# A change to a kernel

A Trainium2 kernel in raw Bass. Each change is traced through the code before it is run; then its result is given, and at the end why.

## The inputs

From the reference program:

~~~python
kernel_name = 'mk_adj_resnorm_d2_adj_r2_ce7e87'
~~~

The reference program's inputs, by name, type and shape:

~~~text
x: float32 [128, 128, 512]
adj: float32 [128, 128, 128]
L0_gnn_Wq: float32 [512, 512]
L0_gnn_Wk: float32 [512, 512]
L0_gnn_Wv: float32 [512, 512]
L0_gnn_Wo: float32 [512, 512]
L1_gnn_router_w: float32 [512, 4]
L1_gnn_router_b: float32 [4]
L1_gnn_expert_w: float32 [4, 512, 512]
L1_gnn_bn_gamma: float32 [4, 512]
L1_gnn_bn_beta: float32 [4, 512]
~~~

## The kernel

This version passes the check below. Parts that the changes do not touch are left out, as marked.

~~~python
from contextlib import ExitStack
import concourse.bass as bass
from concourse import mybir
F32 = mybir.dt.float32
F32R = mybir.dt.float32r
U32 = mybir.dt.uint32
ALU = mybir.AluOpType
ACT = mybir.ActivationFunctionType
AX_X = mybir.AxisListType.X
P = 128
HEADS = 16
EPS = 1e-5
BIG = 3.0e38
UNROLL = 4
KEPT_EVERY = UNROLL
SPAN = 4 * UNROLL
GROUP = 4
def passes(hi_a, lo_a, hi_b, lo_b):
    return ((hi_a, hi_b), (hi_a, lo_b), (lo_a, hi_b))
def is_kept(s):
    return s % KEPT_EVERY == KEPT_EVERY - 1 or s % SPAN == SPAN - 2
def kept_tile(kept, more_kept, s, quad, span):
    if s % SPAN == SPAN - 2:
        return more_kept[:, bass.ds(span, 1), :].rearrange("p a n -> p (a n)")
    return kept[:, bass.ds(quad, 1), :].rearrange("p a n -> p (a n)")
def attention_phase(nc, io, W_hi, W_lo, w_stage, expert_w_in, ident, ones, g_x1, adj_t, hand_over, kept, pair,
                    x1_dram, B, D):
    C = D // P
    HD = D // HEADS
    HC = P // HD
    HALF_SCALE = 0.5 * float(D) ** -0.5
    GN, HALF_N = GROUP * P, GROUP * P // 2
    UNITS = 2 * C // GROUP
    E = len(expert_w_in)
    HEAD_UNITS = 4 * C + UNITS
    TAIL = 2 * UNROLL
    Q, K, V, O = range(4)
    def columns(half):
        return slice(0, GN) if half is None else slice(half * HALF_N, (half + 1) * HALF_N)
    TAIL_UNITS = [(n, 0) for n in range(UNITS, 2 * C)] + [(n, 1) for n in range(UNITS, 2 * C)]
    TAIL_COUNTS = (2, 2, 2, 3, 3, 0, 0, 0)
    def units_so_far(t):
        if t < B - TAIL:
            return HEAD_UNITS + UNITS * t
        return HEAD_UNITS + UNITS * (B - TAIL) + sum(TAIL_COUNTS[:t - (B - TAIL)])
    def units_of_step(t, s, g, last):
        if not last:
            first = (s + 1) % UNROLL * UNITS
            par = (g + 1 + (s + 1) // UNROLL) % 2
            return [(HEAD_UNITS + UNITS * t + k, first + k, None, par) for k in range(UNITS)]
        m = units_so_far(t) - units_so_far(B - TAIL)
        return [(units_so_far(B - TAIL) + m + k, *TAIL_UNITS[m + k], 1)
                for k in range(TAIL_COUNTS[t - (B - TAIL)])]
    e_hi_done, e_lo_done, g_x1_in, g_adj_in, ones_done, x1_out, y_ps, ps_y, router, router_in, zeroed = hand_over
    with ExitStack() as ctx:
        def sb(name, shape, dt=F32):
            return ctx.enter_context(nc.sbuf_tensor(name, shape, dt))
        def sem(name):
            return ctx.enter_context(nc.semaphore(name))
        def heads_wide(at):
            return kept[:, at:at + C, :].rearrange("p a n -> p (a n)")
        neg_s, probs, probs_t = heads_wide(0), heads_wide(C), heads_wide(2 * C)
        x_nat, v_sb, x1 = kept[:, 12:16], kept[:, 16:20], kept[:, 20:24]
        xt_stage = kept[:, 24:28]
        res = kept[:, 28:30]
        adj_nat = kept[:, 30].rearrange("p (u n) -> p u n", u=UNROLL)
        qk = [(g_x1, w_stage[:, 0]), pair]
        expert_staged = [w_stage[:, 0], w_stage[:, 1], w_stage[:, 0], kept[:, 0:C]]
        staged = [w_stage[:, 0], w_stage[:, 1], x1, kept[:, 2 * C:3 * C]]
        def small(at, n):
            return kept[:, 31, at:at + n]
        xt_hi = sb("xt_hi", [P, 2, C, GN], F32R)
        xt_lo = sb("xt_lo", [P, 2, C, GN], F32R)
        o_hi = sb("o_hi", [P, C, P], F32R)
        o_lo = sb("o_lo", [P, C, P], F32R)
        neg_max = small(0 * HEADS, HEADS)
        row_sum = small(1 * HEADS, HEADS)
        abs_max = small(2 * HEADS, HEADS)
        inv_sum = small(3 * HEADS, HEADS)
        row_scale = small(4 * HEADS, HEADS)
        stats = sb("stats", [P, 2, 6])
        mean_var = sb("mean_var", [P, 2, 2])
        var_eps = sb("var_eps", [P, 2])
        rstd = small(5 * HEADS, 2)
        minus_half = small(6 * HEADS, 1)
# ... lines 86 to 91 stand in the diff
        x_in = [sem(f"x_in{i}") for i in range(UNROLL)]
        adj_in = [sem(f"adj_in{i}") for i in range(UNROLL)]
        xt_hi_done, xt_lo_done = sem("xt_hi_done"), sem("xt_lo_done")
        qk_ps = sem("qk_ps")
        qk_done = [sem("qk_even_done"), sem("qk_odd_done")]
        v_ps, v_done = sem("v_ps"), sem("v_done")
        s_ps, min_done, abs_done = sem("s_ps"), sem("min_done"), sem("abs_done")
        exp_done, inv_done, scale_done = sem("exp_done"), sem("inv_done"), sem("scale_done")
        probs_done, pt_ps = sem("probs_done"), sem("pt_ps")
        pt_even, pt_odd = sem("pt_even"), sem("pt_odd")
        pv_ps, o_hi_done, o_lo_done, wo_ps = sem("pv_ps"), sem("o_hi_done"), sem("o_lo_done"), sem("wo_ps")
        res_done, stats_done, mv_done, ve_done = sem("res_done"), sem("stats_done"), sem("mv_done"), sem("ve_done")
        rstd_done, x1_done = sem("rstd_done"), sem("x1_done")
        const_done = sem("const_done")
        minima_begun, xt_turn = sem("minima_begun"), sem("xt_turn")
        stats_go = sem("stats_go")
        LAST = B - TAIL
        def for_steps(eng, body):
            with eng.Fori(0, LAST // TAIL) as i:
                for s in range(TAIL):
                    body(i * TAIL + s, s % UNROLL, i * 2 + s // UNROLL, s // UNROLL, False)
            for s in range(TAIL):
                body(LAST + s, s % UNROLL, (LAST + s) // UNROLL, s // UNROLL, True)
        def exists(step, last, ahead):
            return not last or step + ahead < B
        def place_of(t, k, last):
            return (units_so_far(t) + k) % 2 if last else k % 2
        block = ctx.enter_context(nc.Block())
        @block.sync
        def _(sp):
            def load_first_xt(half):
                at = columns(half)
                sp.dma_start(xt_stage[:, :, at], io["x_t"][0][:, :, at]).then_inc(xt_first[half], 16)
            def load_xt(group):
                sp.dma_start(xt_stage[:, :, :], io["x_t"][group]).then_inc(xt_in, 16)
            def load_w(n):
                sp.dma_start(staged[n], io["w"][n]).then_inc(w_in[n], 16)
            load_first_xt(0)
            load_w(Q)
            load_w(K)
            load_first_xt(1)
            sp.dma_start(adj_nat[:, 0], io["adj"][0]).then_inc(adj_in[0], 16)
            for n in (V, O):
                load_w(n)
            sp.wait_ge(xt_lo_done, 2)
            load_xt(1)
            for s in range(1, UNROLL):
                sp.dma_start(adj_nat[:, s], io["adj"][s]).then_inc(adj_in[s], 16)
            for s in range(UNROLL):
                sp.dma_start(x_nat[:, s], io["x"][s]).then_inc(x_in[s], 16)
            def load_expert_w(e, freed, count):
                sp.wait_ge(freed, count)
                sp.dma_start(expert_staged[e], io["expert_w"][e].rearrange("(c p) k -> p c k", p=P))\
                  .then_inc(expert_w_in[e], 16)
            def body(t, s, i, g, last):
                if s == 0 and not last:
                    sp.wait_ge(xt_lo_done, i * 2 + 4)
                    load_xt(i + 2)
                if exists(t, last, UNROLL):
                    sp.wait_ge(min_done, HEADS * (t + 1))
                    sp.dma_start(adj_nat[:, s], io["adj"][t + UNROLL]).then_inc(adj_in[s], 16)
                    sp.wait_ge(res_done, t + 2)
                    sp.dma_start(x_nat[:, s], io["x"][t + UNROLL]).then_inc(x_in[s], 16)
                if last and t == B - 2:
                    load_expert_w(2, e_lo_done, 1)
                    sp.wait_ge(exp_done, HEADS * B)
                    load_expert_w(3, abs_done, C * B)
                sp.wait_ge(x1_done, t + 1)
                sp.dma_start(x1_dram[i][:, s], x1[:, s]).then_inc(x1_out[s], 16)
                if last and t == B - 7:
                    sp.dma_start(router[:, 0:C * E].rearrange("p (c e) -> p c e", c=C),
                                 io["router_w"].rearrange("(c p) e -> p c e", p=P)).then_inc(router_in, 16)
                    sp.dma_start(router[0:1, C * E:C * E + E], io["router_b"].unsqueeze(0)).then_inc(router_in, 16)
                if last and t == B - 6:
                    load_expert_w(0, s_ps, B - 4)
                    load_expert_w(1, w_lo_done, 2)
                if last and t == B - UNROLL:
                    for n in range(UNROLL):
                        sp.wait_ge(x1_out[n], 32)
                        sp.dma_start(g_x1[:, n], x1_dram[0][:, n]).then_inc(g_x1_in[n], 16)
                        sp.dma_start(adj_t[:, n, 0:P], io["adj_t"][n]).then_inc(g_adj_in[n], 16)
            for_steps(sp, body)
        @block.tensor
        def _(pe):
            def qk_unit(u, half, par, b):
                c, which, at = u % C, u // C, columns(half)
                dst = bank[b][:, at]
                todo = [(w, x, k) for w, x in passes(W_hi, W_lo, xt_hi, xt_lo) for k in range(C)]
                for m, (w, x, k) in enumerate(todo):
                    mm = pe.matmul(dst, w[:, which, k, c * P:(c + 1) * P], x[:, par, k, at],
                                   start=m == 0, stop=m == len(todo) - 1)
                mm.then_inc(qk_ps, 1)
            def v_parts(par, j, b):
                todo = [(x, w, k) for x, w in passes(xt_hi, xt_lo, W_hi, W_lo) for k in range(C)]
                for m, (x, w, k) in enumerate(todo):
                    mm = pe.matmul(bank[b][:, :], x[:, par, k, j * P:(j + 1) * P], w[:, V, k, :],
                                   start=m == 0, stop=m == len(todo) - 1)
                    if m == len(todo) - 1:
                        mm.then_inc(v_ps, 1)
                    yield
            def scores(par, j):
                for c in range(C):
                    for r in range(HC):
                        rows = slice(r * HD, (r + 1) * HD)
                        mm = pe.matmul(bank[r][:, c * P:(c + 1) * P],
                                       qk[par][Q][rows, c, j * P:(j + 1) * P],
                                       qk[par][K][rows, c, j * P:(j + 1) * P], start=True, stop=True)
                mm.then_inc(s_ps, 1)
            for n in range(2 * C):
                if n == 0:
                    pe.wait_ge(xt_lo_done, 1)
                if n % C == 0:
                    pe.wait_ge(w_lo_done, n // C + 1)
                if n >= 2:
                    pe.wait_ge(qk_done[n % 2], n // 2)
                qk_unit(n, 0, 0, BANK_B - n % 2)
            for done in qk_done:
                pe.wait_ge(done, C)
            scores(0, 0)
            pe.wait_ge(w_lo_done, 3)
            for s in range(2):
                for _ in v_parts(0, s, BANK_B - s):
                    pass
            pe.wait_ge(xt_lo_done, 2)
            for n in range(2 * C, HEAD_UNITS):
                if n < 2 * C + 2:
                    pe.wait_ge(v_done, n - 2 * C + 1)
                else:
                    pe.wait_ge(qk_done[n % 2], n // 2)
                if n < 4 * C:
                    qk_unit(n - 2 * C, 1, 0, BANK_B - n % 2)
                else:
                    if n == 4 * C:
                        pe.wait_ge(xt_lo_done, 4)
                    qk_unit(n - 4 * C, None, 1, BANK_B - n % 2)
            pe.wait_ge(const_done, 3)
            def first_products(n, two):
                pe.wait_ge(g_x1_in[n], 16)
                pe.wait_ge(g_adj_in[n], 16)
                pe.wait_ge(ones_done, 2)
                for c in range(C):
                    at = c % 2 * (P + 1)
                    mm = pe.matmul(two[c // 2][:, at:at + P + 1], g_x1[:, n, c * P:(c + 1) * P], adj_t[:, n, 0:P + 1],
                                   start=True, stop=True)
                mm.then_inc(y_ps, 1)
            def spin(n, b=BANK_A):
                for m in range(n):
                    pe.matmul(bank[b][:, :], xt_hi[:, 1, 0, 0:P], xt_hi[:, 1, 0, :], start=True, stop=True)
            def body(t, s, i, g, last):
                def transposes(c):
# ... lines 242 to 253 stand in the diff
                                       start=True, stop=True)
                    if c == C - 1:
                        mm.then_inc(pv_ps, 1)
# ... lines 257 to 264 stand in the diff
                pe.wait_ge(v_done, t + 1)
                chain_bound = last and t >= B - 2
                if chain_bound:
                    pe.wait_ge(qk_done[1], units_so_far(B - 1) // 2)
                for c in range(C):
# ... lines 270 to 283 stand in the diff
                    else:
                        pe.wait_ge(qk_done[place], HEAD_UNITS // 2 + t)
                    qk_unit(u, half, par, BANK_B - place)
                units = units_of_step(t, s, g, last)
                if s == UNROLL - 1 and not last:
                    pe.wait_ge(xt_lo_done, i * 2 + 6)
                for k, unit in enumerate(units[:1]):
                    next_unit(*unit, place_of(t, k, last))
                pe.wait_ge(w_lo_done, 4)
                if last and t == B - 1:
                    first_products(0, bank[BANK_A:BANK_B + 1])
                    first_products(1, bank[0:2])
# ... lines 296 to 303 stand in the diff
                                   start=m == 0, stop=m == len(todo) - 1)
                mm.then_inc(wo_ps, 1)
                for k, unit in enumerate(units[1:], 1):
                    next_unit(*unit, place_of(t, k, last))
            for_steps(pe, body)
            spin(16, 2)
        @block.scalar
        def _(act):
            def cut_w(n):
                act.wait_ge(w_in[n], 16)
                nc.scalar.activation(W_hi[:, n], staged[n], ACT.Copy).then_inc(w_hi_done, 1)
            def copy_qk(n, u, half, par):
                c, which, at = u % C, u // C, columns(half)
                act.wait_ge(qk_ps, n + 1)
                nc.scalar.activation(qk[par][which][:, c, at], bank[BANK_B][:, at], ACT.Copy,
                                     scale=HALF_SCALE if which == Q else 1.0).then_inc(qk_done[0], 1)
            def exps(t, heads):
                for h in heads:
                    act.wait_ge(min_done, HEADS * t + h + 1)
                    nc.scalar.activation(probs[:, h * P:(h + 1) * P], neg_s[:, h * P:(h + 1) * P],
                                         ACT.Exp, bias=neg_max[:, h:h + 1], scale=-1.0,
                                         accum_out=row_sum[:, h:h + 1]).then_inc(exp_done, 1)
            def copy_v(t, s, b):
                act.wait_ge(v_ps, t + 1)
                nc.scalar.activation(v_sb[:, s, :], bank[b][:, :], ACT.Copy).then_inc(v_done, 1)
            def cut_expert(e, freed, last_use):
                act.wait_ge(freed, last_use)
                act.wait_ge(expert_w_in[e], 16)
                nc.scalar.activation(W_hi[:, e], expert_staged[e], ACT.Copy).then_inc(e_hi_done, 1)
            cut_w(Q)
            cut_w(K)
            for n in range(8):
                if n == C:
                    act.wait_ge(w_lo_done, 1)
                    cut_w(V)
                if n % 2 == 0:
                    copy_qk(n, n, 0, 0)
            exps(0, range(0, 6))
            copy_v(0, 0, BANK_B)
            exps(0, range(6, 12))
            copy_v(1, 1, BANK_A)
            exps(0, range(12, HEADS))
            for n in range(2 * C, 4 * C, 2):
                copy_qk(n, n - 2 * C, 1, 0)
                if n == 3 * C - 2:
# ... lines 349 to 357 stand in the diff
                                     ACT.Copy).then_inc(o_hi_done, 1)
                if last and t >= B - 3:
                    e = t - (B - 3)
                    cut_expert(e, *((qk_ps, units_so_far(B - 1)) if e < V else (v_ps, B)))
                here = [(unit, k) for k, unit in enumerate(units_of_step(t, s, g, last)) if place_of(t, k, last) == 0]
                if exists(t, last, 1):
                    exps(t + 1, range(0, 3))
                if exists(t, last, 2):
                    copy_v(t + 2, (s + 2) % UNROLL, BANK_WO)
                for late, heads in ((False, range(3, 9)), (True, range(9, HEADS))):
                    if exists(t, last, 1):
                        exps(t + 1, heads)
                    for unit, k in here:
                        if late == (k > 0):
                            copy_qk(*unit)
            for_steps(act, body)
            cut_expert(O, wo_ps, B)
        @block.vector
        def _(dve):
            def cut_w(n):
                dve.wait_ge(w_hi_done, n + 1)
                nc.vector.tensor_tensor(W_lo[:, n], staged[n], W_hi[:, n].bitcast(F32),
                                        ALU.subtract).then_inc(w_lo_done, 1)
            def rest_of_expert(e):
                dve.wait_ge(e_hi_done, e + 1)
                nc.vector.tensor_tensor(W_lo[:, e], expert_staged[e], W_hi[:, e].bitcast(F32),
                                        ALU.subtract).then_inc(e_lo_done, 1)
            def cut_xt(par, half):
                at = columns(half)
                nc.vector.tensor_copy(xt_hi[:, par, :, at], xt_stage[:, :, at]).then_inc(xt_hi_done, 1)
            def copy_qk(n, u, half, par):
                c, which, at = u % C, u // C, columns(half)
                dve.wait_ge(qk_ps, n + 1)
                nc.vector.tensor_scalar(qk[par][which][:, c, at], bank[BANK_A][:, at],
                                        HALF_SCALE if which == Q else 1.0, None, ALU.mult).then_inc(qk_done[1], 1)
            def minima(t, s):
                dve.wait_ge(adj_in[s], (t - s) * 4 + 16)
                dve.sem_inc(minima_begun, 1)
                for h in range(HEADS):
                    c, r = h // HC, h % HC
                    nc.vector.tensor_tensor_reduce(neg_s[:, h * P:(h + 1) * P],
                                                   bank[r][:, c * P:(c + 1) * P], adj_nat[:, s],
                                                   -2.0, BIG, ALU.add, ALU.min,
                                                   neg_max[:, h:h + 1]).then_inc(min_done, 1)
            def largest(t, c):
                dve.wait_ge(min_done, HEADS * t + HC * (c + 1))
                heads = slice(c * HC, (c + 1) * HC)
                nc.vector.tensor_reduce(abs_max[:, heads],
                                        neg_s[:, c * D:(c + 1) * D].rearrange("p (h m) -> p h m", h=HC),
                                        AX_X, ALU.max, apply_absolute_value=True).then_inc(abs_done, 1)
            def inverse(t, c):
                heads = slice(c * HC, (c + 1) * HC)
                dve.wait_ge(exp_done, HEADS * t + HC * (c + 1))
                nc.vector.reciprocal(inv_sum[:, heads], row_sum[:, heads]).then_inc(inv_done, 1)
            def scales(t, c):
                heads = slice(c * HC, (c + 1) * HC)
                dve.wait_ge(inv_done, C * t + c + 1)
                dve.wait_ge(abs_done, C * t + c + 1)
                nc.vector.scalar_tensor_tensor(out=row_scale[:, heads], in0=abs_max[:, heads], scalar=0.0,
                                               in1=inv_sum[:, heads], op0=ALU.is_gt,
                                               op1=ALU.mult).then_inc(scale_done, 1)
            dve.sem_inc(res_done, 1)
            dve.wait_ge(xt_first[0], 16)
            cut_xt(0, 0)
            cut_w(Q)
            cut_w(K)
            dve.wait_ge(xt_first[1], 16)
            cut_xt(0, 1)
            for n in range(8):
                if n == C:
                    cut_w(V)
                if n % 2:
                    copy_qk(n, n, 0, 0)
            dve.wait_ge(xt_in, 16)
            for half in range(2):
                cut_xt(1, half)
            dve.wait_ge(s_ps, 1)
            minima(0, 0)
            for c in range(C):
                largest(0, c)
                inverse(0, c)
                scales(0, c)
            for n in range(2 * C + 1, 4 * C, 2):
                copy_qk(n, n - 2 * C, 1, 0)
                if n == 3 * C - 1:
                    cut_w(O)
# ... lines 444 to 452 stand in the diff
                    dve.wait_ge(v_ps, t + 2)
                    dve.sem_inc(xt_turn, 1)
                    dve.wait_ge(xt_in, i * 16 + 32)
                    for half in range(2):
                        cut_xt(g, half)
                if last and t >= B - 2:
                    rest_of_expert(t - (B - 2))
                dve.wait_ge(o_hi_done, t + 1)
                nc.vector.tensor_tensor(o_lo[:, :, :], bank[BANK_O][:, :].rearrange("p (c n) -> p c n", c=C),
                                        o_hi[:, :, :].bitcast(F32), ALU.subtract).then_inc(o_lo_done, 1)
                if more:
                    dve.wait_ge(s_ps, t + 2)
                    minima(t + 1, (s + 1) % UNROLL)
                    largest(t + 1, 0)
                    inverse(t + 1, 0)
                    scales(t + 1, 0)
                    largest(t + 1, 1)
                    inverse(t + 1, 1)
                    scales(t + 1, 1)
                    largest(t + 1, 2)
                here = [(unit, k) for k, unit in enumerate(units_of_step(t, s, g, last)) if place_of(t, k, last) == 1]
                for unit, k in here:
                    if k == 0:
                        copy_qk(*unit)
                if more:
                    inverse(t + 1, 2)
                    scales(t + 1, 2)
                    largest(t + 1, 3)
                    inverse(t + 1, 3)
                    scales(t + 1, 3)
                if last and t == B - 1:
                    rest_of_expert(V)
                dve.wait_ge(wo_ps, t + 1)
                dve.wait_ge(x_in[s], i * 16 + 16)
                nc.vector.tensor_tensor(res[:, s % 2], bank[BANK_WO][:, :], x_nat[:, s],
                                        ALU.add).then_inc(res_done, 1)
                dve.wait_ge(res_done, t + 2)
                nc.vector.bn_stats(stats[:, s % 2], res[:, s % 2]).then_inc(stats_done, 1)
                dve.wait_ge(stats_done, t + 1)
                dve.sem_inc(stats_go, 1)
                nc.vector.bn_aggr(mean_var[:, s % 2], stats[:, s % 2]).then_inc(mv_done, 1)
                dve.wait_ge(mv_done, t + 1)
                nc.vector.tensor_scalar(var_eps[:, s % 2:s % 2 + 1], mean_var[:, s % 2, 1:2], EPS, None,
# ... lines 496 to 501 stand in the diff
                dve.wait_ge(rstd_done, t + 1)
                dve.wait_ge(x1_out[s], i * 16 + 16)
# ... lines 504 to 511 stand in the diff
            for s in range(UNROLL):
                pool.sem_inc(x1_out[s], 16)
            nc.gpsimd.memset(ones[:, :], 1.0).then_inc(ones_done, 1)
            nc.gpsimd.memset(adj_t[:, :, P:P + 1], 1.0).then_inc(ones_done, 1)
            nc.gpsimd.memset(minus_half[:, :], -0.5).then_inc(const_done, 1)
            nc.gpsimd.memset(ident[:, :], 0.0).then_inc(const_done, 1)
            pool.wait_ge(const_done, 2)
            nc.gpsimd.affine_select(out=ident[:, :], in_=ident[:, :], compare_op=ALU.not_equal, fill=1.0,
                                    base=0, pattern=[[-1, P]], channel_multiplier=1).then_inc(const_done, 1)
            def xt_low(count, par, half):
                at = columns(half)
                pool.wait_ge(xt_hi_done, count)
                nc.gpsimd.tensor_tensor(xt_lo[:, par, :, at], xt_stage[:, :, at], xt_hi[:, par, :, at].bitcast(F32),
                                        ALU.subtract).then_inc(xt_lo_done, 1)
            def normalise(t, c):
                pool.wait_ge(scale_done, C * t + c + 1)
                part = probs[:, c * D:(c + 1) * D].rearrange("p (h m) -> p h m", h=HC)
                by = row_scale[:, c * HC:(c + 1) * HC].unsqueeze(2).to_broadcast([P, HC, P])
                nc.gpsimd.tensor_tensor(part, part, by, ALU.mult).then_inc(probs_done, 1)
            for n in range(4):
                xt_low(n + 1, n // 2, n % 2)
            for c in range(C):
                normalise(0, c)
            def body(t, s, i, g, last):
                if s == 2 and not last:
                    for half in range(2):
                        xt_low(i * 2 + 5 + half, g, half)
                if last and t == B - 2:
                    pool.wait_ge(s_ps, B)
                    for half in pair:
                        nc.gpsimd.memset(half[:, :, :], 0.0).then_inc(zeroed, 1)
                if exists(t, last, 1):
                    normalise(t + 1, 0)
                    normalise(t + 1, 1)
                    normalise(t + 1, 2)
                    normalise(t + 1, 3)
                pool.wait_ge(ve_done, t + 1)
                nc.gpsimd.tensor_tensor(rstd[:, s % 2:s % 2 + 1], var_eps[:, s % 2:s % 2 + 1],
                                        minus_half[:, :], ALU.pow).then_inc(rstd_done, 1)
            for_steps(pool, body)
def expert_phase(nc, io, W_hi, W_lo, w_stage, expert_w_in, ones, expert_row, kept, more_kept, out_sum, out_sq,
                 x1, adj_t, hand_over, x1_dram, y_dram, B, D, E):
    e_hi_done, e_lo_done, x1_in, adj_in, ones_done, x1_out, y_ps, ps_y, router, router_in, zeroed = hand_over
    C = D // P
    HALF = C // 2
    ROUNDS = SPAN // UNROLL
    with ExitStack() as ctx:
        def sb(name, shape, dt=F32):
            return ctx.enter_context(nc.sbuf_tensor(name, shape, dt))
        def sem(name):
            return ctx.enter_context(nc.semaphore(name))
        def y_of(s):
            both = ps_y[s % 2][:, :, 0:HALF * (P + 1)].rearrange("p b (c n) -> p b c n", c=HALF)
            return both[:, :, :, 0:P], both[:, :, :, P:P + 1]
        def halves_of(ring, s):
            return ring[:, s].rearrange("p (b c n) -> p b c n", b=2, c=HALF)
        router_w = router[:, 0:C * E].rearrange("p (c e) -> p c e", c=C)
        router_b = router[0:1, C * E:C * E + E]
        y_hi, y_lo = sb("y_hi", [P, UNROLL, D], F32R), sb("y_lo", [P, UNROLL, D], F32R)
        products = sb("products", [P, 2, E, C])
        part_score = sb("part_score", [P, 2, E])
        scores = sb("scores", [1, 2, 8])
        best = sb("best", [1, 2, 8])
        best_at = sb("best_at", [1, 2, 8], U32)
        out = sb("g_out", [P, UNROLL, D])
        sq = sb("g_sq", [P, 2, D])
        ps_scores = ctx.enter_context(nc.psum_tensor("ps_scores", [P, 2, E], F32))
        ps_o = [ctx.enter_context(nc.psum_tensor(f"ps_o{i}", [P, D], F32)) for i in range(2)]
        out_stored = [sem(f"out_stored{i}") for i in range(UNROLL)]
        y_hi_done, y_lo_done = sem("y_hi_done"), sem("y_lo_done")
        products_done, part_done = sem("products_done"), sem("part_done")
        scores_ps = sem("scores_ps")
        scores_done, best_done, best_at_done = sem("scores_done"), sem("best_done"), sem("best_at_done")
        expert_done = sem("expert_done")
        route_go = sem("route_go")
        out_ps, out_done, sq_done = sem("out_ps"), sem("out_done"), sem("sq_done")
        filled, sum_done, sqsum_done = sem("filled"), sem("acc_sum_done"), sem("acc_sq_done")
        def for_steps(eng, body):
            def rounds(i, last):
                for n in range(ROUNDS):
# ... lines 592 to 621 left out
        def _(pe):
            def y_product(t, s, rnd):
# ... lines 624 to 626 left out
                for c in range(C):
                    dst = ps_y[s % 2][:, c // HALF, c % HALF * (P + 1):(c % HALF + 1) * (P + 1)]
                    mm = pe.matmul(dst, x1[:, s, c * P:(c + 1) * P], adj_t[:, s, 0:P + 1], start=True, stop=True)
                mm.then_inc(y_ps, 1)
# ... lines 631 to 638 left out
            def out_product(t, s, e, after_one_pass):
# ... lines 640 to 644 left out
                for m, (a, w, k) in enumerate(todo):
                    if m == C:
                        after_one_pass()
                    mm = pe.matmul(ps_o[p][:, :], a[:, s, k * P:(k + 1) * P], w[:, k, :],
                                   start=m == 0, stop=m == len(todo) - 1)
                mm.then_inc(out_ps, 1)
# ... lines 651 to 672 left out
        def _(act):
# ... lines 674 to 678 left out
            def body(t, s, i, last, ends, place, span):
# ... lines 680 to 682 left out
                if is_kept(place):
                    dst = kept_tile(kept, more_kept, place, i, span)
                else:
                    act.wait_ge(out_stored[s], stores_ahead(s, place, span) * 16 + 16)
                    act.wait_ge(sum_done, t + 1)
                    dst = out[:, s]
                nc.scalar.activation(dst, ps_o[s % 2][:, :], ACT.Copy).then_inc(out_done, 1)
# ... lines 690 to 762 left out
def norm_phase(nc, io, ident, ones, expert_row, kept, more_kept, out_sum, out_sq, x1_dram, y_dram, out_dram, B, D, E):
    C = D // P
# ... lines 765 to 769 left out
    SUMS = 4
    LOW = slice(32, 64)
    HIGH_LOW = LOW.stop
    with ExitStack() as ctx:
# ... lines 774 to 800 left out
        ps_sums = ctx.enter_context(nc.psum_tensor("ps_sums", [2 * E, D], F32))
        ps_cols = ctx.enter_context(nc.psum_tensor("ps_cols", [P, C, 2 * E], F32))
        ps_z = [ctx.enter_context(nc.psum_tensor(f"ps_z{i}", [P, D], F32)) for i in range(SUMS)]
# ... lines 804 to 857 left out
        def _(pe):
            pe.wait_ge(into_done, 2)
            for w, acc in enumerate((out_sum, out_sq)):
                for e in range(E):
                    n = w * E + e
                    mm = pe.matmul(ps_sums[:, :], sum_into[:, 2 * E - 1 - n:4 * E - 1 - n], acc[:, e, :], start=n == 0, stop=n == 2 * E - 1)
            mm.then_inc(sums_ps, 1)
# ... lines 865 to 867 left out
            for c in range(C):
                mm = pe.transpose(ps_cols[:, c, :], sums_sb[:, c * P:(c + 1) * P], ident[0:2 * E, 0:2 * E])
            mm.then_inc(cols_ps, 1)
            for m in range(18):
                pe.matmul(ps_z[0][:, 0:P], ident[:, :], ident[:, :], start=True, stop=True)
            pe.wait_ge(cols_done, 1)
            pe.transpose(ps_col_t, cols[:, :, :, :].rearrange("p a w n -> p (a w n)"),
                         ident[:, :]).then_inc(col_t_ps, 1)
# ... lines 876 to 879 left out
            for e in range(E):
                if e == E - 1:
                    pe.wait_ge(mul_done, 1)
                for c in range(C):
                    mm = pe.matmul(row_banks[2 * e % 6][:, c * P:(c + 1) * P], mul_from[:, e * C + c, :],
                                   col_t[:, :], start=True, stop=True)
                mm.then_inc(rows_ps, 1)
                if e == E - 1:
                    pe.wait_ge(add_done, 1)
                for c in range(C):
                    mm = pe.matmul(row_banks[(2 * e + 1) % 6][0:HIGH_LOW, c * P:(c + 1) * P],
                                   add_from[:, e * C + c, :, :].rearrange("k h m -> k (h m)"),
                                   col_t[:, :], start=True, stop=True)
                mm.then_inc(rows_ps, 1)
# ... lines 894 to 896 left out
            def body(t, s, i, last):
# ... lines 898 to 900 left out
                dst = ps_z[s % SUMS][:, :]
                pe.matmul(dst, ident[:, :], y_tile(s, i), start=True, stop=False)
                pe.matmul(dst, pick[:, :], add_row[:, bass.ds(e, 1), :].rearrange("p a n -> p (a n)"),
# ... lines 904 to 906 left out
        def _(dve):
# ... lines 908 to 922 left out
            of_mul = [ident[0:HIGH_LOW, at:at + N].unsqueeze(2).to_broadcast([HIGH_LOW, N, P]) for at in (0, LOW.start)]
            nc.vector.tensor_tensor(mul_from[:, :, :], of_mul[0], of_mul[1], ALU.add).then_inc(mul_from_done, 1)
            for h, at in enumerate((N, LOW.start + N)):
                nc.vector.tensor_copy(add_from[:, :, h, :], ident[0:HIGH_LOW, at:at + N].unsqueeze(2)
# ... lines 927 to 1040 left out
def build(nc, io, out_dram, B, D, E):
    C = D // P
    x1_dram = nc.dram_tensor("x1_scratch", [B // UNROLL, P, UNROLL, D], F32, kind="Internal").ap()
    y_dram = nc.dram_tensor("y_scratch", [B // UNROLL, P, KEPT_EVERY - 1, D], F32, kind="Internal").ap()
    with ExitStack() as ctx:
# ... lines 1046 to 1049 left out
        ident = sb("ident", [P, P])
# ... lines 1051 to 1064 left out
        with ExitStack() as cut:
            adj_t = cut.enter_context(nc.sbuf_tensor("adj_t", [P, UNROLL, P + 8], F32))
# ... lines 1067 to 1069 left out
            g_x1 = cut.enter_context(nc.sbuf_tensor("g_x1", [P, UNROLL, D], F32))
            ps_y = [cut.enter_context(nc.psum_tensor(f"ps_y{i}", [P, 2, D], F32)) for i in range(2)]
            hand_over = e_hi_done, e_lo_done, g_x1_in, g_adj_in, ones_done, x1_out, y_ps, ps_y, router, router_in, zeroed
            attention_phase(nc, io, W_hi, W_lo, w_stage, expert_w_in, ident, ones, g_x1, adj_t, hand_over, kept, (out_sum, out_sq),
# ... lines 1074 to 1076 left out
        norm_phase(nc, io, ident, ones, expert_row, kept, more_kept, out_sum, out_sq, x1_dram, y_dram, out_dram, B, D, E)
# ... lines 1078 to 1083 left out
    B, n, D = x.shape
    E = L1_gnn_expert_w.shape[0]
    C = D // P
# ... lines 1087 to 1110 left out
~~~

## The check

Each version is built for the chip and then run in the instruction-level simulator with its race detector on. The run must end, and the outputs must be finite and agree with the reference within bounds. A version can fail by a data race, a semaphore race, a deadlock, NaN or inf, wrong values, a read of memory that it has not written, or a refusal by the build. The simulator fills memory that was never written with NaN and refuses most reads of bytes that still belong to an earlier tile. The race detector takes semaphore waits and drains, with what follows from them, as order. Queue order serves between TensorE's matmuls and transposes, except in the row-tile case below; on another engine it does not order a compute instruction's write after an earlier compute instruction's read, whatever the distance. It also counts as data races, when nothing orders them, two engines on one PSUM bank and 32-partition quadrant, reads included; two matmuls from different row tiles of one tiling mode into one bank and quadrant; and two Pool instructions in which different Q7 cores both read or both write the same 16 partitions, the cores being counted from each operand's start partition. A wait on an engine's compute instruction covers its earlier compute instructions. Most reads of SBUF or PSUM bytes last written under another tensor's name are refused, padding included.

## Change 1, to the kernel above

~~~diff
--- before.py
+++ after.py
@@ -86,6 +86,7 @@
         others = [ctx.enter_context(nc.psum_tensor(f"att_bank{i}", [P, D], F32)) for i in range(4)]
         bank = [ps_y[1][:, 0], ps_y[1][:, 1], others[0], others[1], ps_y[0][:, 0], ps_y[0][:, 1], others[2], others[3]]
         BANK_A, BANK_B, BANK_O, BANK_WO = 4, 5, 6, 7
+        HALF_LAST = (C - 1) * D + D // 2
         w_in = [sem(f"w_in{i}") for i in range(4)]
         w_hi_done, w_lo_done = sem("w_hi_done"), sem("w_lo_done")
         xt_first, xt_in = [sem(f"xt_first{i}") for i in range(2)], sem("xt_in")
@@ -242,12 +243,19 @@
                     pe.wait_ge(probs_done, 4 * t + c + 1)
                     for r in range(HC):
                         h = c * HC + r
-                        mm = pe.transpose(bank[c][:, r * P:(r + 1) * P], probs[:, h * P:(h + 1) * P],
-                                          ident[:, :])
+                        dst = bank[c][:, r * P:(r + 1) * P]
+                        if h * P >= HALF_LAST:
+                            dst = bank[BANK_WO][:, h * P - HALF_LAST:(h + 1) * P - HALF_LAST]
+                        mm = pe.transpose(dst, probs[:, h * P:(h + 1) * P], ident[:, :])
                     mm.then_inc(pt_ps, 1)
                 def weighted_values(c):
-                    pe.wait_ge(pt_odd if c % 2 else pt_even, 2 * t + c // 2 + 1)
+                    if c % 2:
+                        pe.wait_ge(pt_odd, 2 * t + c // 2 + 1)
+                    else:
+                        pe.wait_ge(pt_even, 3 * t + c // 2 + 1)
                     for r in range(HC):
+                        if c == C - 1 and r == HC // 2:
+                            pe.wait_ge(pt_even, 3 * t + 3)
                         h = c * HC + r
                         mm = pe.matmul(bank[BANK_O][r * HD:(r + 1) * HD, c * P:(c + 1) * P],
                                        v_sb[:, s, h * HD:(h + 1) * HD], probs_t[:, h * P:(h + 1) * P],
@@ -257,8 +265,8 @@
                 def some_values(n):
                     for _ in range(n):
                         next(values, None)
+                pe.wait_ge(res_done, t + 1)
                 if exists(t, last, 2):
-                    pe.wait_ge(res_done, t + 1)
                     values = v_parts((g + (s + 2) // UNROLL) % 2, (s + 2) % UNROLL, BANK_WO)
                 else:
                     values = iter(())
@@ -270,14 +278,13 @@
                     if chain_bound:
                         spin((7 if t == B - 2 else 10, 3, 4, 2)[c] if c != 2 or t == B - 1 else 3)
                     transposes(c)
-                some_values(6)
                 for c in range(C):
                     weighted_values(c)
                 if exists(t, last, 1):
                     for n, done in enumerate(qk_done):
                         pe.wait_ge(done, HEAD_UNITS // 2 + t if not last else (units_so_far(t) + 1 - n) // 2)
                     scores((g + (s + 1) // UNROLL) % 2, (s + 1) % UNROLL)
-                some_values(6)
+                some_values(3 * C)
                 def next_unit(n, u, half, par, place):
                     if last:
                         pe.wait_ge(qk_done[place], n // 2)
@@ -296,8 +303,6 @@
                 pe.wait_ge(o_lo_done, t + 1)
                 if exists(t, last, 2):
                     pe.wait_ge(v_done, t + 3)
-                else:
-                    pe.wait_ge(res_done, t + 1)
                 todo = [(a, w, k) for a, w in passes(o_hi, o_lo, W_hi, W_lo) for k in range(C)]
                 for m, (a, w, k) in enumerate(todo):
                     mm = pe.matmul(bank[BANK_WO][:, :], a[:, k, :], w[:, O, k, :],
@@ -349,9 +354,9 @@
                     cut_w(O)
             copy_qk(4 * C, 0, None, 1)
             def body(t, s, i, g, last):
-                for c in (1, 3):
+                for c, n in ((1, D), (3, D // 2)):
                     act.wait_ge(pt_ps, 4 * t + c + 1)
-                    nc.scalar.activation(probs_t[:, c * D:(c + 1) * D], bank[c][:, :],
+                    nc.scalar.activation(probs_t[:, c * D:c * D + n], bank[c][:, 0:n],
                                          ACT.Copy).then_inc(pt_odd, 1)
                 act.wait_ge(pv_ps, t + 1)
                 nc.scalar.activation(o_hi[:, :, :], bank[BANK_O][:, :].rearrange("p (c n) -> p c n", c=C),
@@ -444,9 +449,13 @@
             def copy_pt(t, c):
                 dve.wait_ge(pt_ps, 4 * t + c + 1)
                 nc.vector.tensor_copy(probs_t[:, c * D:(c + 1) * D], bank[c][:, :]).then_inc(pt_even, 1)
+            def copy_last_pt(t):
+                dve.wait_ge(pt_ps, 4 * t + C)
+                nc.vector.tensor_copy(probs_t[:, HALF_LAST:C * D], bank[BANK_WO][:, 0:D // 2]).then_inc(pt_even, 1)
             copy_pt(0, 0)
             copy_qk(4 * C + 1, 1, None, 1)
             copy_pt(0, 2)
+            copy_last_pt(0)
             def body(t, s, i, g, last):
                 more = exists(t, last, 1)
                 if s == 2 and not last:
@@ -496,6 +505,8 @@
                                         ALU.add).then_inc(ve_done, 1)
                 if more:
                     copy_pt(t + 1, 0)
+                    copy_pt(t + 1, 2)
+                    copy_last_pt(t + 1)
                 for unit, k in here:
                     if k > 0:
                         copy_qk(*unit)
@@ -504,8 +515,6 @@
                 nc.vector.tensor_scalar(x1[:, s], res[:, s % 2], mean_var[:, s % 2, 0:1],
                                         rstd[:, s % 2:s % 2 + 1], ALU.subtract,
                                         ALU.mult).then_inc(x1_done, 1)
-                if more:
-                    copy_pt(t + 1, 2)
             for_steps(dve, body)
         @block.gpsimd
         def _(pool):
~~~

### Trace

1. Hunks, in order.
- `HALF_LAST = (C - 1) * D + D // 2`: new constant.
- `transposes`: heads with `h * P >= HALF_LAST` now land in `bank[BANK_WO]` (bank 7) instead of `bank[3]`.
- `weighted_values`: `pt_even` counted 3 a step; new wait `3 * t + 3` at c=3, r=2.
- PE body: `res_done >= t + 1` becomes unconditional at the top.
- First `some_values(6)` removed; all `3 * C` value matmuls into bank 7 follow `scores`.
- The `else` wait on `res_done` before the Wo matmuls is removed.
- ACT copies only `bank[3][:, 0:D//2]`; `pt_odd` stays 2 a step.
- DVE: new `copy_last_pt` reads `bank[7][:, 0:D//2]`, writes `probs_t[:, HALF_LAST:C*D]`, increments `pt_even`; called in the prologue.
- DVE body: `copy_pt(t+1, 2)` and `copy_last_pt(t+1)` placed right after `copy_pt(t+1, 0)`.
- The late `copy_pt(t+1, 2)` after the `x1` write is removed.

2. Numbers. The constant `4 * t + c + 1` gives C=4, so D=512, HD=32, HC=4, UNITS=2, HEAD_UNITS=18, HALF_LAST=1792=14·128. Heads 14 and 15 go to bank 7 columns 0:128 and 128:256. ACT fills `probs_t` 1536:1792 (heads 12, 13), DVE fills 1792:2048. Every column is written before use. All operands are fp32; DVE may read PSUM, with one PSUM input. No space is added.

3. `pt_even`. The prologue gives 1, 2, 3 for t=0. The body of step t gives 3t+4, 3t+5, 3t+6 when `more`. PE at step t waits 3t+1 (c=0), 3t+2 (c=2), 3t+3 (c=3, r=2, head 14): t=0 gives 1, 2, 3; t=1 gives 4, 5, 6; t=B-1 gives 3B, supplied by DVE body B-2. All increments come from DVE in the order 0, 2, last. Each wait names the right copy. `copy_last_pt` waits `pt_ps >= 4t+4`, the last transpose of c=3, which the Trainium skill (PSUM — Partial Sum Buffer) says completes after the earlier matmuls.

4. Bank 7, writers and readers in step t.
- Transposes(t, 3) against the DVE residual read of step t-1: that add raises `res_done` to t+1 (one initial `sem_inc`, then one a step). `pe.wait_ge(res_done, t + 1)` at the top covers it, the last two steps included.
- Against ACT `copy_v(t+1)` from bank 7 (step t-1): PE waited `v_done >= t+2` in step t-1. For t=0 the prologue's value matmuls and `copy_v` use banks 4 and 5 only.
- `copy_last_pt(t)` against the value matmuls: they now follow `pe.wait_ge(pt_even, 3 * t + 3)`. The generator emits nothing until `some_values`, and 3·C=12 drains all 12 matmuls, so `v_ps` still fires.
- ACT `copy_v(t+2)` waits `v_ps >= t+3`, behind that PE wait, so ACT and DVE are never on bank 7 together.
- Wo matmuls: behind `v_done >= t+3`; in steps B-2 and B-1, behind `pt_even` and the top `res_done` wait, which replaces the removed one.
- The 12-matmul groups start with `start=True` and nothing else writes bank 7 between start and stop.
Bank 7 is ordered throughout.

5. `probs_t` 1792:2048 written by DVE against PE's reads in step t: the write for t+1 waits `pt_ps >= 4(t+1)+4`, a PE instruction after `weighted_values` of step t. At the end, the DMA into `expert_staged[3] = kept[:, 0:C]` hits `neg_s`, not `probs_t`. At the start `staged[O] = kept[:, 2C:3C]` aliases `probs_t`; `cut_w(O)` on DVE precedes the prologue copies, and `copy_last_pt(0)` is a later DVE write to bytes that `cut_w(O)` read. Is that ordered? Queue order does not do it. The wait is `pt_ps >= 4`; PE's prologue waits `qk_done[1] >= n // 2` up to n=17, i.e. 8, which is DVE's `copy_qk(15)`, issued after `cut_w(O)` at n=11. A wait on a DVE instruction covers the earlier ones, so the chain closes it.

6. Deadlock in ordinary steps? DVE body t now blocks on `pt_ps >= 4(t+1)+4` before `copy_qk` (k>0) and before the `x1` write. For PE to reach transposes(t+1, 3) it needs: the end of step t, whose `next_unit` k=1 waits `qk_done[1] >= 9 + t`; `res_done >= t+2`, raised earlier in DVE body t; `v_done >= t+2`; `probs_done >= 4(t+1)+4`. `qk_done[1]` is 9 after the prologue (4+4+1) and gains one a step, so 9+t was reached in body t-1. Pool's `normalise(t+1, 0..3)` needs `scales(t+1, 3)`, earlier in DVE body t, and precedes Pool's `ve_done` wait. None depends on the delayed `copy_qk` or `x1`. Step t+1's own `qk_done[1] >= 9+t+1` wait stands after `weighted_values`, by which point DVE has passed `copy_last_pt`. ACT's c=1 and c=3 copies depend on `pt_ps` only. No cycle here.

7. Tail steps. Let U = `units_so_far(B-8)` = 18+2(B-8), even. With `TAIL_COUNTS` (2,2,2,3,3,0,0,0): B-8 gives U, B-7 U+2, B-6 U+4, B-5 U+6, B-4 U+9, B-3 onward U+12.
- Step B-5: units U+6, U+7, U+8, places 0, 1, 0. PE waits `n // 2`: unit U+8 waits `qk_done[0] >= U/2+4`, the ACT copy of U+6 (k=0, early). DVE's unit U+7 is k=1, late, and is first needed at step B-4's `scores` wait.
- Step B-4: units U+9, U+10, U+11, places 1, 0, 1. U+9 waits `qk_done[1] >= U/2+4`: odd units through U+7, done. U+11 waits `qk_done[1] >= U/2+5`: the copy of U+9, k=0, which stands before the `wo_ps` wait in DVE body B-4. No cycle.
- U+11 is k=2, copied after the new `copy_last_pt(B-3)`. Does PE need it before transposes(B-3, 3)? `chain_bound = last and t >= B - 2` is false at B-3. The need comes at the `scores` wait, `(U+12)//2 = U/2+6`, after `weighted_values`. It is met.
- Step B-2: `pe.wait_ge(qk_done[1], units_so_far(B - 1) // 2)` = U/2+6 before the transposes, met in DVE body B-4; body B-3 has no units. `spin` writes bank 4, not 7.
The tail runs through.

8. The moved `copy_pt(t+1, 2)` reads bank 2 after `pt_ps >= 4(t+1)+3`. The next writer, `scores(t+2)`, follows the `pt_even` wait 3(t+1)+2. Bank 3's next writer follows `pt_odd >= 2t+2`. Transposes(t+1, c) against `minima(t+1)` reading banks 0 to 3: `probs_done` chains through `min_done >= 16(t+1)+4(c+1)`, head 4c+3, while bank c is last read at head 12+c. For c=0 that chain alone is short; `res_done >= t+2` follows all of `minima(t+1)` on DVE and closes it. For t=0, PE's prologue wait on `qk_done[1] >= 8` follows `minima(0, 0)`.

9. The `x1` write lost only the neighbour after it; it keeps `rstd_done` and `x1_out` waits. Pool's `rstd` write follows `ve_done >= t+1`; the read of that `rstd` slot two steps earlier precedes the `ve_done` instruction on DVE. `scores(t+1)` and ACT's `exps(t+1)` now precede the value matmuls; `copy_v(t+2)` waits `v_ps`, which depends on no later ACT work.

10. Forecast. No fault was found: counts match, all of `probs_t` is written, and no wait cycle forms in the ordinary or tail steps. The riskiest new access is `copy_last_pt` reading bank 7 ahead of the value and Wo matmuls, closed by `pe.wait_ge(pt_even, 3 * t + 3)`; next is the transpose into bank 7 against the residual read, closed by the unconditional `pe.wait_ge(res_done, t + 1)`. The version is expected to pass.

Verdict before the run: it passes the check (chance of passing: 88 in 100).

### Result

The version passed the check.

## Why change 1 passed

A near version failed with a data race:

~~~text
PsumBankConflict: PSUM bank conflict (core 0): Activation READ(att_bank1) and the earlier DVE READ(att_bank1) both use PSUM bank 5, partitions 0-31, and nothing orders them: the earlier instruction is DVE instruction #64 and engine Activation is only synchronized with DVE instructions through #60.
Prior Instruction I-3844 : DVE TensorCopy wait:S[pt_ps]>=4 out=[dt.float32@kept_set+5888:[[16384, 128], [1, 256]]] in=[dt.float32@att_bank1_set+256:[[512, 128], [1, 256]]]  update:S[pt_even]++1
[cut]
~~~

From that version to this one (the hunks that bear on the fault; one other is left out):

~~~diff
--- before.py
+++ after.py
@@ -87,4 +87,5 @@
         bank = [ps_y[1][:, 0], ps_y[1][:, 1], others[0], others[1], ps_y[0][:, 0], ps_y[0][:, 1], others[2], others[3]]
         BANK_A, BANK_B, BANK_O, BANK_WO = 4, 5, 6, 7
+        HALF_LAST = (C - 1) * D + D // 2
         w_in = [sem(f"w_in{i}") for i in range(4)]
         w_hi_done, w_lo_done = sem("w_hi_done"), sem("w_lo_done")
@@ -243,6 +244,8 @@
                     for r in range(HC):
                         h = c * HC + r
-                        mm = pe.transpose(bank[c][:, r * P:(r + 1) * P], probs[:, h * P:(h + 1) * P],
-                                          ident[:, :])
+                        dst = bank[c][:, r * P:(r + 1) * P]
+                        if h * P >= HALF_LAST:
+                            dst = bank[BANK_WO][:, h * P - HALF_LAST:(h + 1) * P - HALF_LAST]
+                        mm = pe.transpose(dst, probs[:, h * P:(h + 1) * P], ident[:, :])
                     mm.then_inc(pt_ps, 1)
                 def weighted_values(c):
@@ -263,6 +266,6 @@
                     for _ in range(n):
                         next(values, None)
+                pe.wait_ge(res_done, t + 1)
                 if exists(t, last, 2):
-                    pe.wait_ge(res_done, t + 1)
                     values = v_parts((g + (s + 2) // UNROLL) % 2, (s + 2) % UNROLL, BANK_WO)
                 else:
@@ -446,11 +447,14 @@
                 if n == 3 * C - 1:
                     cut_w(O)
-            def copy_pt(t, c, skip=0):
+            def copy_pt(t, c):
                 dve.wait_ge(pt_ps, 4 * t + c + 1)
-                nc.vector.tensor_copy(probs_t[:, c * D + skip:(c + 1) * D], bank[c][:, skip:D]).then_inc(pt_even, 1)
+                nc.vector.tensor_copy(probs_t[:, c * D:(c + 1) * D], bank[c][:, :]).then_inc(pt_even, 1)
+            def copy_last_pt(t):
+                dve.wait_ge(pt_ps, 4 * t + C)
+                nc.vector.tensor_copy(probs_t[:, HALF_LAST:C * D], bank[BANK_WO][:, 0:D // 2]).then_inc(pt_even, 1)
             copy_pt(0, 0)
             copy_qk(4 * C + 1, 1, None, 1)
             copy_pt(0, 2)
-            copy_pt(0, 3, D // 2)
+            copy_last_pt(0)
             def body(t, s, i, g, last):
                 more = exists(t, last, 1)
@@ -503,5 +507,5 @@
                     copy_pt(t + 1, 0)
                     copy_pt(t + 1, 2)
-                    copy_pt(t + 1, 3, D // 2)
+                    copy_last_pt(t + 1)
                 for unit, k in here:
                     if k > 0:
~~~

The riskiest place is the split of the last `probs_t` chunk between ACT and DVE. The check counts two engines on one PSUM bank and quadrant as a race when nothing orders them, reads included. The Trainium skill (PSUM — Partial Sum Buffer) agrees: two readers collide even on disjoint columns.

The near version left heads 14 and 15 in `bank[3]`, which is `others[1]`, that is `att_bank1`. `copy_pt(0, 3, D // 2)` read columns 256:512, matching `att_bank1_set+256` and `wait:S[pt_ps]>=4` in I-3844. The ACT read is cut from the message; it is likely the copy of `bank[c][:, 0:n]` for c=3, which waits on `pt_ps >= 4` and not on DVE's copy. The message's "bank 5" is the physical bank, not the index in `bank`.

Before the change ACT alone copied all of `bank[3]`, so the split created the pair. This version keeps it right with `dst = bank[BANK_WO][...]` for `h * P >= HALF_LAST` (1792) and `copy_last_pt`, so ACT reads `bank[3]` and DVE reads `bank[7]`.

Bank 7 is then ordered by the unconditional `pe.wait_ge(res_done, t + 1)` before the transposes and by `pe.wait_ge(pt_even, 3 * t + 3)` before the value and Wo matmuls. On the chip: not run.

The trace in hindsight. Step 4 decided it, by ordering every access to bank 7; step 2 placed ACT's columns 1536:1792 and DVE's 1792:2048. No step that the verdict rests on is false, but two remarks are. Step 8 calls the `probs_done` chain short for c=0: `normalise` waits on `scale_done`, which DVE's `scales(t + 1, c)` raises after all of `minima(t + 1)`, and a wait on a DVE instruction covers the earlier ones, so that chain alone suffices. Step 9 says that ACT's `exps(t+1)` precede the value matmuls, but those matmuls follow `scores(t+1)` on PE with no wait on these exps.

The trace did not state why heads 14 and 15 leave `bank[3]`. Step 8 covered that bank's next writer and its earlier `minima` reads, but not an ACT and DVE pair of readers, which the near version hit.

No step rested on left-out lines; C=4 was inferred from `4 * t + c + 1`, and the message's 256-column read agrees with D=512. The pass settles, for the simulator, the absence of a wait cycle (steps 6, 7) and the alias chain behind `cut_w(O)` (step 5).

To carry over. When a PSUM evacuation is split between ScalarE and VectorE, check that the halves lie in different banks or quadrants, or are ordered by a wait; disjoint columns are not enough. If a half moves to a borrowed bank, order it against that bank's previous reader and next writer.
